# A change to a kernel

A Trainium2 kernel in raw Bass. Each change is traced through the code before it is run; then its result is given, and at the end why.

## The inputs

From the reference program:

~~~python
kernel_name = 'mk_seq_preln_d2_jaxref_r4_c357a1'
~~~

The reference program's inputs, by name, type and shape:

~~~text
L0_attn_x: float32 [4, 1024, 256]
L0_attn_Wp: float32 [256, 256]
L0_attn_bp: float32 [256]
L0_attn_Wq: float32 [256, 256]
L0_attn_bq: float32 [256]
L0_attn_Wk: float32 [256, 256]
L0_attn_bk: float32 [256]
L0_attn_Wv: float32 [256, 256]
L0_attn_bv: float32 [256]
L0_attn_Wo: float32 [256, 256]
L0_attn_bo: float32 [256]
L0_ffn_router_w: float32 [256, 8]
L0_ffn_router_b: float32 [8]
L0_ffn_expert_up: float32 [8, 1024, 256]
L0_ffn_expert_down: float32 [8, 256, 1024]
L1_attn_Wq: float32 [1024, 256]
L1_attn_Wk: float32 [1024, 256]
L1_attn_Wv: float32 [1024, 256]
L1_attn_Wa: float32 [1024, 256]
L1_attn_ba: float32 [1024]
L1_attn_Wb: float32 [16, 256]
L1_attn_bb: float32 [16]
L1_attn_Wg: float32 [16, 256]
L1_attn_bg: float32 [16]
L1_attn_WaR: float32 [1024, 256]
L1_attn_baR: float32 [1024]
L1_attn_Wo: float32 [256, 1024]
L1_attn_ln_w: float32 [256]
L1_attn_ln_b: float32 [256]
L1_ffn_w_gate: float32 [704, 256]
L1_ffn_w_up: float32 [704, 256]
L1_ffn_w_down: float32 [256, 704]
~~~

## The kernel

This version passes the check below. Parts that the changes do not touch are left out, as marked.

~~~python
from contextlib import ExitStack
import numpy as np
import concourse.bass as bass
from concourse import mybir
ALU = mybir.AluOpType
ACT = mybir.ActivationFunctionType
F32 = mybir.dt.float32
BF16 = mybir.dt.bfloat16
U32 = mybir.dt.uint32
AX = mybir.AxisListType.X
P = 128
D = 256
KD = D // P
# ... lines 14 to 24 left out
    def link(self, ins, apart=False):
# ... lines 26 to 57 left out
def attention_and_experts(nc, consts, wf, I):
    w, T, E, F = consts["experts"]
    x_in, wa, B, S, H = consts["attention"]
# ... lines 61 to 77 left out
    ZB = 6
    UB = 3
    XB = 3
    with ExitStack() as stack:
# ... lines 82 to 92 left out
        xring = early[:, 0:RING].rearrange("p (j d) -> p j d", d=D); up = m.sb("up", [P, UB, KD, F]); down = m.sb("down", [P, E * FB * D]); scr = m.sb("scr", [P, 7168])
# ... lines 94 to 96 left out
        up_rows = w["upT"].rearrange("e (k p) f -> p (e k) f", p=P)
# ... lines 98 to 127 left out
        padpos = m.sb("padpos", [P, E]); padidx = m.sb("padidx", [P, E], U32); where = m.sb("where", [1, 3, P], U32)
# ... lines 129 to 145 left out
        up_loaded = [m.sem(f"up_loaded{b}") for b in range(UB)]; zs_loaded = [m.sem(f"zs_loaded{b}") for b in range(ZB)]; sT_psum = m.sem("sT_psum"); sT_ready = m.sem("sT_ready"); up_psum = m.sem("up_psum"); h_ready = m.sem("h_ready")
# ... lines 147 to 160 left out
        def need(eng, sem, at):
            if at > 0:
                eng.wait_ge(sem, at)
        @block.sync
        def _(sp):
# ... lines 166 to 187 left out
                sp.dma_start(slot[P - 1:P, par, TB + 1, D:C3], slot[0:1, par, 1, D:C3]).then_inc(edges[b], 16)
                need(sp, qkv_ready, b * TB + TB)
                sp.dma_start(slot[1:P, par, 0, D:C3], slot[0:P - 1, par, TB, D:C3]).then_inc(edges[b], 16)
                sp.dma_start(slot[0:1, par, 0, D:C3], slot[P - 1:P, par, TB, D:C3]).then_inc(edges[b], 16)
            def store(n):
                need(sp, y_ready, n + 1)
                for u, j in enumerate(tiles_of(n)):
                    sp.dma_start(acc_rows[n // NP2, :, j, :], y[:, (n // 2) % 2, 2 * (n % 2) + u, :]).then_inc(stored[n % 4], 16)
            def load_down(e):
                sp.dma_start(down[:, e * EW:(e + 1) * EW].rearrange("p (k f) -> p k f", k=FB), w["downT"][e].rearrange("(k p) f -> p k f", p=P)).then_inc(w_loaded, 16)
            for s in STEPS:
                if s >= 0 and s + 4 < NPAIR:
                    load_x(s + 4)
                if here(s) and s % NP2 == NP2 - 1:
                    shift_edges(s // NP2)
                if here(s - 3) and s - 3 < NPAIR - 1:
                    store(s - 3)
            sp.wait_ge(av_ready, NPAIR)
            for e in range(E - 1):
# ... lines 207 to 213 stand in the diff
                sp.wait_ge(scattered[b], 16 * 2 * ST * ((GROUPS - b + XB - 1) // XB))
            def load_raw(k):
                src, rows_, cols, _, _ = items[k]
                if k >= 2:
                    sp.wait_ge(w_read, k - 1)
                sp.dma_start(raw[0:rows_, k % 2, 0:cols], src).then_inc(raw_loaded[k % 2], 16)
            FULL = 4 + PACE * len(items)
            def early_weights(n):
                if n == FULL:
                    sp.wait_ge(wT_ready, len(items))
                    sp.dma_start(ffw, packed).then_inc(w_loaded, 16)
                if n == FULL + 3:
                    sp.wait_ge(w_loaded, 16 * (E + 1))
                for dst, src in consts["early_loads"][n - FULL - 3:n - FULL - 2] if n >= FULL + 3 else []:
                    sp.dma_start(dst, src).then_inc(early_loaded, 16)
            for n in range(SLOT_TILES):
                if n % PACE == 0 and n // PACE < len(items):
                    load_raw(n // PACE)
                early_weights(n)
                if n >= ZB:
# ... lines 234 to 241 stand in the diff
        def _(pool):
            pc = Chain(pool, pool_chain)
            numbers = token[:].rearrange("p (b j) -> p b j", j=TB)
            pc.link(nc.gpsimd.memset(neg[:], -1.0))
            nc.gpsimd.iota(numbers[:, :, 0:TB - 1], [[S, B], [1, TB - 1]], base=1, channel_multiplier=TB).then_inc(made, 1)
            nc.gpsimd.iota(numbers[:, :, TB - 1], [[S, B]], base=0, channel_multiplier=TB).then_inc(made, 1)
            nc.gpsimd.iota(lane[:], [[0, 1]], base=0, channel_multiplier=1, allow_small_or_imprecise_dtypes=True).then_inc(made, 1)
            nc.gpsimd.iota(col[:], [[1, P]], base=0, channel_multiplier=0, allow_small_or_imprecise_dtypes=True).then_inc(made, 1)
            nc.gpsimd.iota(base[:], [[REGION, E]], base=0, channel_multiplier=0, allow_small_or_imprecise_dtypes=True).then_inc(made, 1)
            nc.gpsimd.iota(step[:], [[P, T // P]], base=0, channel_multiplier=0, allow_small_or_imprecise_dtypes=True).then_inc(made, 1)
            nc.gpsimd.iota(pad[:, D:D + 1].bitcast(U32), [[0, 1]], base=T, channel_multiplier=1).then_inc(made, 1)
            pool.wait_ge(rest_loaded, 16 * REST)
            def roots(s):
                need(pool, var_ready, s + 1)
                need(pool, z_ready, 2 * (s - 1))
                par = s % 2
                pc.link(nc.gpsimd.tensor_tensor(rstd[:, par, :], ve[:, par, :], mhalf[:].to_broadcast([P, 2]), ALU.pow))
                pc.link(nc.gpsimd.tensor_tensor(nb[:, par, :], mv[:, par, :, 0], rstd[:, par, :], ALU.mult))
                nc.gpsimd.tensor_tensor(nb[:, par, :], nb[:, par, :], neg[:, 0:2], ALU.mult).then_inc(rstd_ready, 1)
# ... lines 261 to 272 left out
            def scatter(g, half):
# ... lines 274 to 276 left out
                for s in range(half * ST // 2, (half + 1) * ST // 2):
                    for r in range(2):
                        nc.gpsimd.indirect_dma_start(slots[:], bass.IndirectOffsetOnAxis(ap=idx[:, b, r, s:s + 1], axis=0),
# ... lines 280 to 296 left out
            for n in range(SLOT_TILES):
# ... lines 298 to 301 left out
                nc.gpsimd.indirect_dma_start(acc[:], bass.IndirectOffsetOnAxis(ap=zs[:, n % ZB, D:D + 1].bitcast(U32), axis=0),
# ... lines 303 to 306 left out
        def _(dve):
# ... lines 308 to 486 left out
            nc.vector.tensor_copy(where[0:1, :, :], ps_tab.rearrange("p (c t) -> p c t", c=3)).then_inc(where_ready, 1)
# ... lines 488 to 523 left out
        def _(act):
# ... lines 525 to 535 left out
            def turned(s):
                need(act, zT_psum, s + 1)
                need(act, qkv_psum, 2 * (s - 1))
                nc.scalar.copy(zT[:, s % 2], ps_z[:].rearrange("p (k u t) -> p k u t", k=KD, u=2)).then_inc(zT_ready, 1)
# ... lines 540 to 543 left out
            def turned_out(n):
                need(act, oT_psum, n + 1)
                need(act, proj_psum, n - 1)
                nc.scalar.copy(oT[:, n % 2], ps_oT[:].rearrange("p (k u t) -> p k u t", k=KD, u=2)).then_inc(oT_ready, 1)
# ... lines 548 to 553 left out
            def turned_rows(g, half):
                need(act, zT2_psum, 2 * g + half + 1)
                need(act, logit_psum, g)
                nc.scalar.copy(zT2[:, :, 2 * half:2 * half + 2, :], ps_r[:].rearrange("p (k u t) -> p k u t", k=KD, u=2)).then_inc(zT2_ready, 1)
# ... lines 558 to 580 left out
            def copy_sT(n):
                act.wait_ge(sT_psum, n + 1)
                nc.scalar.copy(zsT[:, n % 2], ps_z[:, 0:D].rearrange("p (k t) -> p k t", k=KD)).then_inc(sT_ready, 1)
# ... lines 584 to 588 left out
            def turned_weights(k):
                _, rows_, cols, j, r = items[k]
                act.wait_ge(wT_psum, k + 1)
                if j < 2:
                    ins = nc.scalar.copy(guT[:, j, :, r * P:r * P + rows_], ps_w[:, 0:KD * P].rearrange("p (k t) -> p k t", k=KD)[:, :, 0:rows_])
                else:
                    nc.scalar.copy(downT[:, 0:4, r * P:(r + 1) * P], ps_w[:, 0:4 * P].rearrange("p (k t) -> p k t", k=4))
                    nc.scalar.copy(downT[:, 4, r * P:(r + 1) * P], ps_w[:, 4 * P:5 * P])
                    ins = nc.scalar.copy(downT[0:I - 5 * P, 5, r * P:(r + 1) * P], ps_w[0:I - 5 * P, 5 * P:6 * P])
                ins.then_inc(wT_ready, 1)
            act.wait_ge(pad_ready, 1)
            for e in range(E):
                at = act.value_load(padidx[0:1, e:e + 1], min_val=0, max_val=DUMP)
                act.dma_start(slots[bass.ds(at, P), :], pad[:]).then_inc(padded, 16)
# ... lines 603 to 612 left out
        def _(pe):
            mm, turn = nc.tensor.matmul, nc.tensor.transpose
            pe.wait_ge(loaded, 16 * LOADS)
            pe.wait_ge(made_dve, 2)
            def joined_weights():
# ... lines 618 to 622 left out
                for k in range(KD):
                    for lo, hi in ((0, 512), (512, C3)):
                        for i in range(KD):
                            ins = mm(ps_qkv[k][:, lo:hi], wpn[:, i, k * P:(k + 1) * P], win[:, i, lo:hi], start=(i == 0), stop=(i == KD - 1))
# ... lines 627 to 629 left out
                for lo, hi in ((0, 512), (512, C3)):
                    for i in range(KD):
                        ins = mm(ps_qkv[0][:, lo:hi], bpb[:, i, :], win[:, i, lo:hi], start=(i == 0), stop=(i == KD - 1))
# ... lines 633 to 640 left out
            def products(s, u):
# ... lines 642 to 646 left out
                for lo, hi in ((0, 512), (512, C3)):
                    for k in range(KD):
                        ins = mm(ps_qkv[u][:, lo:hi], zT[:, s % 2, k, u, :], wc[:, k, lo:hi], start=(k == 0), stop=(k == KD - 1))
                ins.then_inc(qkv_psum, 1)
            def turned_out(n):
                need(pe, av_ready, n + 1)
                need(pe, oT_ready, n)
                for k in range(KD):
                    for u in range(2):
                        for q_ in range(3):
                            ins = mm(ps_oT[:, (k * 2 + u) * P:(k * 2 + u + 1) * P], av[:, u, q_, k * P:(k + 1) * P], ident[:], start=(q_ == 0), stop=(q_ == 2))
                ins.then_inc(oT_psum, 1)
            def projected(n):
                need(pe, oT_ready, n + 1)
                need(pe, y_ready, n)
                for u in range(2):
                    for k in range(KD):
                        ins = mm(ps_o[:, u * D:(u + 1) * D], oT[:, n % 2, k, u, :], wo[:, k, :], start=(k == 0), stop=(k == KD - 1))
# ... lines 665 to 676 left out
            def logits(g):
                need(pe, zT2_ready, 2 * g + 2)
                for s in range(ST):
                    for k in range(KD):
                        ins = mm(ps_l[:, s * E:(s + 1) * E], zT2[:, k, s, :], rw[:, k, :], start=(k == 0), stop=(k == KD - 1))
                ins.then_inc(logit_psum, 1)
            def ranks(g):
# ... lines 684 to 686 left out
                mm(ps_k, tri[:], hsum[:, b].rearrange("p s e -> p (s e)"), start=True, stop=False)
                mm(ps_k, ones[:], before[:, b, 0:ST, :].rearrange("p s e -> p (s e)"), start=False, stop=True).then_inc(rank_psum, 1)
# ... lines 689 to 714 left out
            mm(ps_cnt, ones[:], before[:, (GROUPS - 1) % 2, ST, :], start=True, stop=True).then_inc(count_psum, 1)
            pe.wait_ge(table_ready, 1)
            for i in range(3):
                ins = mm(ps_tab[:, i * P:(i + 1) * P], table[:, i:i + 1], ident[:], start=True, stop=True)
# ... lines 719 to 722 left out
            def load_experts(n0):
                for n in range(n0, min(n0 + 2, SLOT_TILES)):
                    expert[n] = pe.value_load(where[0:1, 0, n:n + 1], min_val=0, max_val=(E - 1) * EW)
# ... lines 726 to 732 left out
            def up_half(n, j):
                pe.wait_ge(sT_ready, n + 1)
                pe.wait_ge(up_loaded[n % UB], 16 * (n // UB + 1))
                if n >= 1:
                    pe.wait_ge(h_ready, 2 * (n - 1) + j + 1)
                for f in range(HB):
                    for k in range(KD):
                        ins = nc.tensor.matmul(ps_up[j][:, f * P:(f + 1) * P], up[:, n % UB, k, (j * HB + f) * P:(j * HB + f + 1) * P], zsT[:, n % 2, k, :],
                                               start=(k == 0), stop=(k == KD - 1))
                ins.then_inc(up_psum, 1)
            def down_rows(n):
                if n >= 2:
                    pe.wait_ge(ye_ready, n - 1)
                for j in range(2):
                    pe.wait_ge(h_ready, 2 * n + j + 1)
                    for f in range(j * HB, (j + 1) * HB):
                        ins = nc.tensor.matmul(ps_dn[n % 2][:, 0:D], hT[:, n % 2, f, :], down[:, bass.ds(expert[n] + f * D, D)], start=(f == 0), stop=(f == FB - 1))
# ... lines 750 to 776 left out
C = 32
# ... lines 778 to 788 left out
    half = (row[:, None] // 64 == np.arange(2)[None, :]).astype(np.float32)
# ... lines 790 to 796 left out
def delta_and_feed_forward(nc, consts, out, T, I):
    w, x_out, B, S, H, DH = consts["delta"]
    DI = H * DH
    NHP = H // 2
    NCH = S // C
    NG = H // HG
# ... lines 803 to 807 left out
    with ExitStack() as stack:
# ... lines 809 to 812 left out
        wx, wo = consts["early_tiles"]
        wbg = m.sb("wbg", [P, KD, 2 * H])
        ba = m.sb("ba", [P, 2, DI]); bbg = m.sb("bbg", [P, 2 * H]); lnw = m.sb("lnw", [P, KD]); lnb = m.sb("lnb", [P, KD])
        x = m.sb("x", [P, D]); z = m.sb("z", [P, D]); xz = m.sb("xz", [P, D]); xn = m.sb("xn", [P, D]); xnT = m.sb("xnT", [P, 2, KD, P]); y = m.sb("y", [P, D])
        st = m.sb("st", [P, 2, 6]); mv = m.sb("mv", [P, 2, 2]); ve = m.sb("ve", [P, 2]); rstd = m.sb("rstd", [P, 2])
        sp = m.sb("sp", [P, 2, DI]); KT = m.sb("KT", [P, NHP, P]); QT = m.sb("QT", [P, NHP, P]); v = m.sb("v", [P, DI])
# ... lines 819 to 828 left out
        names = ("ready loaded x_loaded var_ready rstd_ready z_ready xz_ready xz_stored xn_ready xT_psum xT_ready a_psum a_ready sp_ready k_psum k_ready q_psum q_ready "
                 "bg_psum bg_ready bge_ready n_psum n_ready sig_ready scal_ready v_psum v_ready vn_ready g_psum g_ready prod_ready decay_ready e_done km_psum km_ready gram_psum gram_done "
                 "tt_ready chain pool_chain cleared w_psum w_ready u_psum u_ready ub_ready p_psum wr_ready ds_psum s_updated dr_psum r_updated "
                 "o_psum o_ready scaled rows_read oT_psum oT_ready out_psum out_ready added").split()
        (ready, loaded, x_loaded, var_ready, rstd_ready, z_ready, xz_ready, xz_stored, xn_ready, xT_psum, xT_ready, a_psum, a_ready, sp_ready, k_psum, k_ready, q_psum, q_ready,
         bg_psum, bg_ready, bge_ready, n_psum, n_ready, sig_ready, scal_ready, v_psum, v_ready, vn_ready, g_psum, g_ready, prod_ready, decay_ready, e_done, km_psum, km_ready, gram_psum, gram_done,
# ... lines 835 to 837 left out
        un = unit[:].rearrange("p (u c) -> p u c", u=3)
# ... lines 839 to 861 left out
        once = lambda i, g: i * NG + (g + 1)
        chunk_rows = lambda a, i, b: a[i * C + b * S:i * C + b * S + C, :]
        LOADS, READY = 7, 6
        LAST = NCH - 1
# ... lines 866 to 894 left out
        ps_z, ps_h, ps_y = un[:, 1], [Bp[:, 0:512], Bp[:, 512:1024]], un[:, 0]
        ps_g, ps_u = [A[:, 0:512], A[:, 512:1024]], [Cp[:], un[:, 2]]
# ... lines 897 to 905 left out
        def need(eng, sem, at):
            if at > 0:
                eng.wait_ge(sem, at)
# ... lines 909 to 911 left out
        def every_period(period):
            for i in range(-1, NCH):
                period(i, i % 2)
        def exists(n):
            return n < NCH
        def flags(i):
            return i >= 0, i + 1 < NCH, i + 2 < NCH, i >= 1
        block = stack.enter_context(nc.Block())
        @block.sync
        def _(sp_):
# ... lines 922 to 928 left out
            first = [(mhalf[:], consts["mhalf"]), (ident[:], consts["ident"]),
                     *[(dst[:, kk:kk + 1], w[name][kk * P:(kk + 1) * P].unsqueeze(1)) for dst, name in ((lnw, "ln_w"), (lnb, "ln_b")) for kk in range(KD)]]
# ... lines 931 to 941 left out
            def period(i, par):
                state, prepare, norm, put = flags(i)
                if norm:
                    residual(i + 2)
                    if i + 3 < NCH:
# ... lines 947 to 950 left out
            def load_trip(t):
                wait_added(sp_, LATE if ORDER[t] % 2 == 0 else NCH)
                sp_.dma_start(xs[:, t % XB], trip_rows(x_out, t)).then_inc(xs_loaded[t % XB], 16)
            sp_.wait_ge(v_psum, 2 * NCH)
# ... lines 955 to 968 left out
        def _(pool):
# ... lines 970 to 979 left out
            def scaled_values(i, par, g):
                need(pool, v_ready, i * 2 + (g // 2 + 1))
# ... lines 982 to 1052 left out
        def _(dve):
# ... lines 1054 to 1076 left out
            def add_bias(n, u):
                need(dve, a_psum, n * 4 + u + 1)
                cols = slice((u % 2) * 512, (u % 2 + 1) * 512)
                tt(sp[:, u // 2, cols], un[:, RATE_BANK[u]], ba[:, u // 2, cols], ALU.add).then_inc(a_ready, 1)
            def gates_in(n):
                need(dve, bg_psum, n + 1)
                tt(bg[:], un[:, 0, 0:2 * H], bbg[:], ALU.add).then_inc(bg_ready, 1)
# ... lines 1084 to 1087 left out
            def norms_of_keys(n):
                need(dve, n_psum, n + 1)
                nc.vector.tensor_scalar(ssm[:], un[:, 1, 0:H], 1e-24, None, ALU.max).then_inc(n_ready, 1)
            def products(n, par, rec, half):
                hs = slice(half * HB, (half + 1) * HB)
                need(dve, g_ready, n * 6 + ((2, 3), (6, 5))[rec][half])
                need(dve, q_ready, n * 2 + 2)
                need(dve, km_ready, (n - 1) * NG + 4)
                if half == 0:
                    need(dve, rows_read, n)
                up, down = places(eG, rec)[:, hs], places(eGn, rec)[:, hs]
                key, query = tokens(KT[:, hs]), tokens(QT[:, hs])
                FS_, FR_ = (FSl[:], FRl[:]) if half == 0 else (FSh[:, par], FRh[:, par])
                if rec == 0:
                    tt(tokens(FS_[:, :, 0, :]), up[:, :, :, 1:PL], key, ALU.mult)
                    tt(tokens(FS_[:, :, 1, :]), up[:, :, :, 0:C], key, ALU.mult)
                    tt(tokens(FS_[:, :, 2, :]), up[:, :, :, 1:PL], query, ALU.mult)
                else:
                    tt(tokens(FR_[:, :, 0, :]), up[:, :, :, 1:PL], key, ALU.mult)
                    tt(tokens(FR_[:, :, 1, :]), up[:, :, :, 1:PL], query, ALU.mult)
# ... lines 1108 to 1115 left out
            def gram_out(n, par, g):
                need(dve, gram_psum, once(n, GRAMS.index(g)))
                lo, hi = BANKS[GRAMS.index(g)]
                tt(gm[:, par, g], un[:, lo:hi + 1, 0:10 * C], mask[:].unsqueeze(1).to_broadcast([P, 2, 10 * C]), ALU.mult).then_inc(gram_done, 1)
            def triangle_in(n, par):
                need(dve, gram_done, n * NG + NG)
                need(dve, scal_ready, n + 1)
                need(dve, xz_ready, n + (2 if exists(n + 1) else 1))
# ... lines 1124 to 1137 left out
            def state_rows(i, g):
                need(dve, w_psum, once(i, g))
                need(dve, vn_ready, once(i, g))
                tt(W[:, 0], wu[:, :, 0], by_head(v[:, g * GW:(g + 1) * GW]), ALU.subtract).then_inc(w_ready, 1)
            def clipped(i, par, g):
                need(dve, p_psum, once(i, g))
# ... lines 1144 to 1148 left out
            def update(i, g, rec):
                need(dve, (ds_psum, dr_psum)[rec], once(i, g))
# ... lines 1151 to 1205 left out
            def period(i, par):
                state, prepare, norm, put = flags(i)
                n, pn = i + 1, 1 - par
# ... lines 1209 to 1211 left out
                if prepare:
                    products(n, pn, 0, 1)
# ... lines 1214 to 1226 left out
                if prepare:
                    products(n, pn, 1, 1)
# ... lines 1229 to 1234 left out
                if prepare:
                    products(n, pn, 0, 0)
                    gram_out(n, pn, 2)
# ... lines 1238 to 1241 left out
                if prepare:
                    products(n, pn, 1, 0)
# ... lines 1244 to 1247 left out
                if prepare:
                    gram_out(n, pn, 3)
                    decays(pn, 0)
                    decays(pn, 1)
# ... lines 1252 to 1257 left out
                if prepare:
                    gram_out(n, pn, 0)
                    gram_out(n, pn, 1)
                    triangle_in(n, pn)
# ... lines 1262 to 1317 left out
        def _(act):
            def copy_xT(n, par):
                need(act, xT_psum, n + 1)
                for kk in range(KD):
                    ins = nc.scalar.activation(xnT[:, par, kk, :], un[:, 1, kk * P:(kk + 1) * P], ACT.Identity, bias=lnb[:, kk:kk + 1], scale=lnw[:, kk:kk + 1])
                ins.then_inc(xT_ready, 1)
            def rate_exp(n, u):
                need(act, a_ready, n * 4 + u + 1)
                a = sp[:, u // 2, (u % 2) * 512:(u % 2 + 1) * 512]
                nc.scalar.activation(a, a, ACT.Exp, scale=-1.0).then_inc(e_done, 1)
            def rate_log(n, rec):
                need(act, e_done, n * 4 + 2 * rec + 2)
                nc.scalar.activation(sp[:, rec], sp[:, rec], ACT.Ln, bias=1.0).then_inc(sp_ready, 1)
            def keys(n, half):
                need(act, decay_ready, n)
                need(act, k_psum, n * 2 + half + 1)
                bank = un[:, 1 + half]
                dst = KT[:, half * HB:(half + 1) * HB]
                nc.scalar.copy(dst, bank.rearrange("p (h t) -> p h t", t=P))
                nc.scalar.activation(sq[:, half * HB:(half + 1) * HB], bank.rearrange("p (h t) -> p h t", t=P), ACT.Square).then_inc(k_ready, 1)
            def queries(n, half):
                need(act, q_psum, n * 2 + half + 1)
# ... lines 1340 to 1346 stand in the diff
            def growth(n, rec, part):
                need(act, tt_ready if rec else decay_ready, n)
                need(act, g_psum, n * 6 + GROWN[rec].index(part) + 3 * rec + 1)
                h0, h1 = GU[part]
                cols = slice(h0 * B * PL, h1 * B * PL)
                src = un[:, part, 0:(h1 - h0) * B * PL]
                nc.scalar.activation(eG[:, rec, cols], src, ACT.Exp)
                nc.scalar.activation(eGn[:, rec, cols], src, ACT.Exp, scale=-1.0).then_inc(g_ready, 1)
            def turned_keys(n, g):
                need(act, km_psum, once(n, g))
                nc.scalar.copy(Km[:, g].rearrange("p r j t -> p (r j t)"), un[:, KEY_BANK[g]]).then_inc(km_ready, 1)
            def solved(i, g, rec):
                need(act, u_psum, i * (2 * NG) + 2 * g + rec + 1)
                nc.scalar.copy(U[:, rec], wu[:, :, 2 + rec]).then_inc(u_ready, 1)
                if i == LAST:
                    return
                need(act, u_ready, i * (2 * NG) + 2 * g + rec + 1)
                if rec == 0:
                    need(act, dr_psum, i * NG + g)
                else:
                    need(act, ds_psum, once(i, g))
                for b in range(B):
                    ins = nc.scalar.copy(Ub[rows_of(b), :, :, b, :], U[rows_of(b), rec])
                ins.then_inc(ub_ready, 1)
            def outputs(i, g):
                need(act, o_psum, once(i, g))
                nc.scalar.copy(by_head(o[:, g % 2, :]), po[:, :, 1]).then_inc(o_ready, 1)
            def turned_outputs(i, g):
                need(act, oT_psum, once(i, g))
                bank = un[:, OUT_BANK[g]]
                nc.scalar.copy(oT[:, 2 * g:2 * g + 2, :], bank[:, 0:2 * P].rearrange("p (h t) -> p h t", t=P)).then_inc(oT_ready, 1)
            def result(i):
                need(act, out_psum, i + 1)
                wait_added(act, i)
                nc.scalar.copy(y[:], un[:, 0, 0:D]).then_inc(out_ready, 1)
            def copy_zT(t, p):
# ... lines 1383 to 1385 left out
                nc.scalar.copy(zqT[t % 2][:, 2 * p:2 * p + 2].rearrange("p u k t -> p (u k t)"), ps_z).then_inc(zT_ready, 1)
# ... lines 1387 to 1391 left out
            def copy_hT(n):
# ... lines 1393 to 1395 left out
                nc.scalar.copy(hqT[:, n % 2, 0:4, :], ps_h[0].rearrange("p (k t) -> p k t", k=4))
                nc.scalar.copy(hqT[:, n % 2, 4, :], ps_h[1][:, 0:P])
                nc.scalar.copy(hqT[0:I - 5 * P, n % 2, 5, :], ps_h[1][0:I - 5 * P, P:2 * P]).then_inc(hT_ready, 1)
# ... lines 1399 to 1414 left out
            def tile_out(n):
                t, u = divmod(n, UN)
                act.wait_ge(y_psum, n + 1)
                if t > 0:
                    act.wait_ge(stored[u], 16 * t)
                nc.scalar.copy(ys[:, u, :], ps_y[:, 0:D]).then_inc(y_ready, 1)
            def period(i, par):
                state, prepare, norm, put = flags(i)
                n, pn = i + 1, 1 - par
                if prepare:
                    for part in GROWN[0]:
                        growth(n, 0, part)
                if put:
                    turned_outputs(i - 1, 3)
                if prepare:
                    keys(n, 0)
                    keys(n, 1)
                if state and i < LAST:
                    turned_keys(i, 3)
                if i == LAST:
                    nc.scalar.preload_act_table_set("silu_and_others")
                if prepare:
                    queries(n, 0)
# ... lines 1438 to 1443 stand in the diff
                    growth(n, 1, 1)
                if state:
                    solved(i, 0, 1)
                    outputs(i, 0)
                if prepare:
                    growth(n, 1, 0)
                if norm:
                    copy_xT(i + 2, par)
                if state:
                    solved(i, 1, 0)
                if norm:
                    rate_exp(i + 2, 0)
                if state:
                    solved(i, 1, 1)
                    outputs(i, 1)
                if norm:
                    rate_exp(i + 2, 1)
                    rate_log(i + 2, 0)
                if i == LAST:
# ... lines 1463 to 1478 left out
                if norm:
                    rate_exp(i + 2, 2)
                if state:
                    solved(i, 3, 0)
                    turned_outputs(i, 2)
                if norm:
                    rate_exp(i + 2, 3)
                if i == LAST:
                    copy_zT(0, 0)
                if state:
                    solved(i, 3, 1)
                if i == LAST:
                    copy_zT(0, 1)
                if prepare:
                    values(n, 0)
                    turned_keys(n, 1)
                if state:
                    outputs(i, 3)
                if prepare:
# ... lines 1498 to 1505 stand in the diff
            copy_xT(0, 0)
            for u in range(4):
                rate_exp(0, u)
            rate_log(0, 0)
            rate_log(0, 1)
            every_period(period)
            for n in range(NT):
                t, u = divmod(n, UN)
                more = t + 1 < TRIPS
                silus(n, 0)
                if n == 0:
                    turned_outputs(LAST, 3)
                if n >= 2:
                    copy_hT(n - 2)
                if u == 2 and more:
                    z_above(t + 1)
                silus(n, 1)
                if n == 0:
                    result(LAST)
# ... lines 1525 to 1537 left out
        def _(pe):
            mm = nc.tensor.matmul
            def turn_x(n):
                need(pe, xn_ready, n + 1)
                need(pe, g_ready, (n - 1) * 6 + 5)
                for kk in range(KD):
                    ins = nc.tensor.transpose(un[:, 1, kk * P:(kk + 1) * P], xn[:, kk * P:(kk + 1) * P], ident[:])
                ins.then_inc(xT_psum, 1)
            def rates(n, par, u, kk):
                if kk == 0 and u == 0:
                    need(pe, xT_ready, n + 1)
                    need(pe, g_ready, (n - 1) * 6 + 6)
                elif kk == 0 and u == 1:
                    need(pe, gram_done, once(n - 1, 0))
                elif kk == 0:
                    need(pe, a_ready, n * 4 + (1, 3)[u - 2])
                    need(pe, gram_done, once(n - 1, 1))
                    need(pe, out_ready, n - 2)
                bank, cols = un[:, RATE_BANK[u]], slice((u % 2) * 512, (u % 2 + 1) * 512)
                ins = mm(bank, xnT[:, par, kk, :], wx[:, kk, u // 2, cols], start=(kk == 0), stop=(kk == KD - 1))
                if kk == KD - 1:
                    ins.then_inc(a_psum, 1)
            def turned(bank, par, j, half):
                for hp in range(HB):
                    for kk in range(KD):
                        col = (half * HB + hp) * P
                        ins = mm(bank[:, hp * P:(hp + 1) * P], wx[:, kk, j, col:col + P], xnT[:, par, kk, :], start=(kk == 0), stop=(kk == KD - 1))
                return ins
            def keys(n, par, half):
                need(pe, g_ready, n * 6 + 2 + half)
                turned(un[:, 1 + half], par, 2, half).then_inc(k_psum, 1)
            def queries(n, par, half):
                need(pe, k_ready, n * 2 + half + 1)
                turned(un[:, 1 + half], par, 3, half).then_inc(q_psum, 1)
            def values(n, par, half, kk):
                if kk == 0 and half == 0:
# ... lines 1574 to 1582 stand in the diff
                need(pe, km_ready, (n - 1) * NG + 4)
                need(pe, g_ready, n * 6 + 1)
                for kk in range(KD):
                    ins = mm(un[:, 0, 0:2 * H], xnT[:, par, kk, :], wbg[:, kk, :], start=(kk == 0), stop=(kk == KD - 1))
                ins.then_inc(bg_psum, 1)
            def norms_of_keys(n, half):
                if half == 0:
                    need(pe, q_ready, n * 2 + 1)
                    need(pe, k_ready, n * 2 + 2)
                for hp in range(half * HB, (half + 1) * HB):
                    for b in range(B):
                        ins = mm(un[rows_of(b), 1, 2 * hp:2 * hp + 2], sq[:, hp, rows_of(b)], sel[:], start=True, stop=True)
                if half == 1:
                    ins.then_inc(n_psum, 1)
            def growth(n, rec, part):
                need(pe, sp_ready, n * 2 + rec + 1)
                if rec == 0:
                    if part == 0:
# ... lines 1601 to 1607 stand in the diff
                    need(pe, bg_ready, n + 1)
                elif part == 1:
# ... lines 1610 to 1615 stand in the diff
                    ins = mm(bank[:, (hp - h0) * B * PL:(hp - h0 + 1) * B * PL], sp[:, rec, hp * P:(hp + 1) * P], cum[:], start=True, stop=True)
                ins.then_inc(g_psum, 1)
            def gram(n, par, g):
                k = GRAMS.index(g)
                lo, hi = BANKS[k]
                need(pe, prod_ready, n * 4 + (2 if k < 2 else 4))
                if k == 0:
                    need(pe, g_ready, n * 6 + 5)
                else:
                    need(pe, gram_done, once(n, k - 1))
                    if k == 1:
                        need(pe, g_ready, n * 6 + 6)
                    if k < 3 and exists(n + 1):
                        need(pe, a_ready, (n + 1) * 4 + k)
                for rec in range(2):
                    for b, q_, j in heads:
                        f, hp, rw = feat(q_), g * HJ + j, rows_of(b)
                        F, kinds, first = (FSof, 3, 0) if rec == 0 else (FRof, 2, HJ * C)
                        out = un[rw, (lo, hi)[q_], 0:kinds * 4 * C].rearrange("p (k c) -> p k c", k=kinds)[:, :, first + j * C:first + (j + 1) * C]
                        ins = mm(out, KmT[f, rec, hp, rw], F(par, hp)[f, :, rw], start=True, stop=True)
                ins.then_inc(gram_psum, 1)
            def turned_keys(n, g):
                bank = un[:, KEY_BANK[g]]
                if g == 0:
                    need(pe, gram_done, once(n, 3))
                elif g == 1:
                    if exists(n + 1):
                        need(pe, a_ready, (n + 1) * 4 + 4)
                    need(pe, out_ready, n - 1)
                elif g == 2:
                    need(pe, gram_done, once(n, 3))
                    need(pe, oT_ready, once(n - 1, 2))
                else:
                    need(pe, oT_ready, n * NG)
                    if exists(n + 1):
# ... lines 1651 to 1657 left out
            def state_rows(i, par, g):
                need(pe, scaled, once(i, g))
                need(pe, u_ready, i * (2 * NG) + 2 * g)
                for rec in range(2):
                    for b, q_, j in heads:
                        f, hp, rw = feat(q_), g * HJ + j, rows_of(b)
                        F = (FSof, FRof)[rec](par, hp)
                        ins = mm(wu[rw, q_, rec, j], F[f, 0, rw], M[f, rec, hp, b, :], start=True, stop=True)
                ins.then_inc(w_psum, 1)
            def state_predicted(i, par, g):
                need(pe, o_ready, i * NG + g)
                for b, q_, j in heads:
                    f, hp, rw = feat(q_), g * HJ + j, rows_of(b)
                    mm(po[rw, q_, 0, j], FSof(par, hp)[f, 1, rw], M[f, 0, hp, b, :], start=(j == 0), stop=False, skip_group_check=True)
            def state_outputs(i, par, g):
                for b, q_, j in heads:
                    f, hp, rw = feat(q_), g * HJ + j, rows_of(b)
                    mm(po[rw, q_, 1, j], FSof(par, hp)[f, 2, rw], M[f, 0, hp, b, :], start=False, stop=False, skip_group_check=True)
                    ins = mm(po[rw, q_, 1, j], FRof(par, hp)[f, 1, rw], M[f, 1, hp, b, :], start=False, stop=False, skip_group_check=True)
                if g == 1:
                    ins.then_inc(rows_read, 1)
            def solve(i, g, rec):
                need(pe, (w_ready, wr_ready)[rec], once(i, g))
                if g == 0 and rec == 0:
                    need(pe, tt_ready, i + 1)
                for b, q_, j in heads:
                    rw = rows_of(b)
                    ins = mm(wu[rw, q_, 2 + rec, j], TT[rw, of_solve(g, q_, rec, j), :], W[rw, rec, q_, j], start=True, stop=True)
                ins.then_inc(u_psum, 1)
            def inner_predicted(i, par, g):
                need(pe, u_ready, i * (2 * NG) + 2 * g + 1)
                for b, q_, j in heads:
                    rw = rows_of(b)
                    ins = mm(po[rw, q_, 0, j], gm[rw, par, g, q_, (4 + j) * C:(5 + j) * C], U[rw, 0, q_, j], start=False, stop=True, skip_group_check=True)
                ins.then_inc(p_psum, 1)
            def inner_outputs(i, par, g, rec):
# ... lines 1694 to 1696 left out
                for b, q_, j in heads:
                    rw = rows_of(b)
                    ins = mm(po[rw, q_, 1, j], gm[rw, par, g, q_, (first + j) * C:(first + 1 + j) * C], U[rw, rec, q_, j], start=False, stop=(rec == 1), skip_group_check=True)
                if rec == 1:
                    ins.then_inc(o_psum, 1)
            def state_update(i, g, rec):
                need(pe, ub_ready, i * (2 * NG) + 2 * g + rec + 1)
                need(pe, km_ready, once(i, g))
                if rec == 0:
                    need(pe, r_updated, i * NG + g)
                else:
                    need(pe, s_updated, once(i, g))
                for q_ in range(2):
                    for j in range(HJ):
                        ins = mm(Cp[feat(q_), j * B * DH:(j + 1) * B * DH], Km[:, g, rec, j, DH * q_:DH * (q_ + 1)],
                                 Ub[:, q_, j].rearrange("p b e -> p (b e)"), start=True, stop=True)
                ins.then_inc((ds_psum, dr_psum)[rec], 1)
            def turned_outputs(i, g):
                bank = un[:, OUT_BANK[g]]
                need(pe, o_ready, once(i, g))
                if g == 3:
                    if exists(i + 2):
                        need(pe, g_ready, (i + 2) * 6 + 1)
                    elif exists(i + 1):
                        need(pe, km_ready, once(i + 1, 1))
                    else:
                        need(pe, out_ready, i)
                elif g > 0:
                    need(pe, oT_ready, once(i, g - 1))
                elif exists(i + 1):
# ... lines 1727 to 1732 stand in the diff
            def result(i, part):
                if part == 0:
                    need(pe, oT_ready, (i + 1) * NG)
                    if exists(i + 2):
                        need(pe, gram_done, once(i + 2, 1))
                for hp in (2 * part, 2 * part + 1):
                    ins = mm(un[:, 0, 0:D], oT[:, hp, :], wo[:, hp, :], start=(hp == 0), stop=(hp == NHP - 1))
                if part == 3:
                    ins.then_inc(out_psum, 1)
            def transpose_z(t, p):
                if t == 0:
                    pe.wait_ge(v_ready, 2 * NCH)
                pe.wait_ge(qz_ready, t + 1)
                need(pe, zT_ready, t * 2 + p)
                for u in (2 * p, 2 * p + 1):
                    for k in range(KD):
                        col = ((u - 2 * p) * KD + k) * P
                        ins = nc.tensor.transpose(ps_z[:, col:col + P], qz[:, u, k * P:(k + 1) * P], ident[:])
                ins.then_inc(zT_psum, 1)
            def gate_up(n, j):
# ... lines 1753 to 1758 left out
                else:
                    pe.wait_ge(oT_ready, once(LAST, 2))
                for g, bank in ((0, ps_g[j]), (1, ps_u[j])):
                    for k in range(KD):
                        ins = mm(bank[:, 0:HI], zqT[t % 2][:, u, k, :], guT[:, g, k, j * HI:(j + 1) * HI], start=(k == 0), stop=(k == KD - 1))
# ... lines 1764 to 1771 left out
            def down(n):
                pe.wait_ge(hT_ready, n + 1)
                need(pe, y_ready, n)
                mm(ps_y[:, 0:D], ident[:], xs[:, (n // UN) % XB, n % UN, :], start=True, stop=False)
                for k in range(IC):
                    width = min(P, I - k * P)
                    ins = mm(ps_y[:, 0:D], hqT[0:width, n % 2, k, :], downT[0:width, k, :], start=False, stop=(k == IC - 1))
                ins.then_inc(y_psum, 1)
            def period(i, par):
                state, prepare, norm, put = flags(i)
                n, pn = i + 1, 1 - par
                carry = state and i < LAST
                if prepare:
                    for part in GROWN[0]:
                        growth(n, 0, part)
                if put:
                    turned_outputs(i - 1, 3)
                if prepare:
                    keys(n, pn, 0)
                    keys(n, pn, 1)
                if carry:
                    turned_keys(i, 3)
                if prepare:
                    queries(n, pn, 0)
                    queries(n, pn, 1)
                if state:
                    solve(i, 0, 0)
                if prepare:
# ... lines 1800 to 1806 stand in the diff
                    inner_predicted(i, par, 0)
                if carry:
                    state_update(i, 0, 0)
                if prepare:
                    growth(n, 1, 2)
                    growth(n, 1, 1)
                if state:
                    solve(i, 0, 1)
                    inner_outputs(i, par, 0, 0)
                if prepare:
                    growth(n, 1, 0)
                if state:
                    inner_outputs(i, par, 0, 1)
                if norm:
                    turn_x(i + 2)
                if state:
                    state_rows(i, par, 1)
                if carry:
                    state_update(i, 0, 1)
                if state:
# ... lines 1827 to 1834 left out
                if prepare:
                    gram(n, pn, 2)
                if state:
                    inner_predicted(i, par, 1)
                if carry:
                    state_update(i, 1, 0)
                if norm:
                    rates(i + 2, par, 1, 0)
                if state:
                    solve(i, 1, 1)
                    inner_outputs(i, par, 1, 0)
                if norm:
                    rates(i + 2, par, 1, 1)
                if prepare:
                    gram(n, pn, 3)
                if state:
                    inner_outputs(i, par, 1, 1)
                if carry:
                    state_update(i, 1, 1)
                if state:
                    state_rows(i, par, 2)
                if put:
# ... lines 1857 to 1866 stand in the diff
                    result(i - 1, 2)
                if state:
                    solve(i, 2, 0)
                    state_outputs(i, par, 2)
                if put:
                    result(i - 1, 3)
                if state:
                    inner_predicted(i, par, 2)
                if carry:
                    state_update(i, 2, 0)
                if state:
                    turned_outputs(i, 0)
                if norm:
                    rates(i + 2, par, 2, 0)
                if state:
                    solve(i, 2, 1)
                    inner_outputs(i, par, 2, 0)
                    turned_outputs(i, 1)
                if norm:
                    rates(i + 2, par, 2, 1)
# ... lines 1887 to 1900 left out
                    turned_outputs(i, 2)
                    inner_predicted(i, par, 3)
                if norm:
                    rates(i + 2, par, 3, 1)
                if carry:
                    state_update(i, 3, 0)
                if i == LAST:
                    transpose_z(0, 0)
                if prepare:
                    values(n, pn, 0, 0)
                if state:
                    solve(i, 3, 1)
                    inner_outputs(i, par, 3, 0)
                if i == LAST:
                    transpose_z(0, 1)
                if prepare:
                    values(n, pn, 0, 1)
                    turned_keys(n, 1)
                if state:
                    inner_outputs(i, par, 3, 1)
# ... lines 1921 to 1928 stand in the diff
                    state_predicted(n, pn, 0)
            pe.wait_ge(ready, 16 * READY)
            turn_x(0)
            pe.wait_ge(early_loaded, 16 * len(consts["early_loads"]))
            for u in range(4):
                for kk in range(KD):
                    rates(0, 0, u, kk)
            pe.wait_ge(loaded, 16 * LOADS)
            every_period(period)
            for n in range(NT):
                t, u = divmod(n, UN)
                turn = u == 3 and t + 1 < TRIPS
                gate_up(n, 0)
                if n == 0:
                    turned_outputs(LAST, 3)
                if n >= 2:
                    transpose_h(n - 2)
                gate_up(n, 1)
                if n == 0:
                    for part in range(4):
# ... lines 1949 to 1958 left out
def fp4_feed_forward(nc, x_in, consts, w, x_out, T, I):
    with ExitStack() as stack:
        lw, _, _, _, H, DH = consts["delta"]
        DI, NHP = H * DH, H * DH // P
        held = Scope(nc, stack, "early")
        early = held.sb("buffer", [P, 24 * D + 24 * (D + 2)])
        wx = early[:, 0:KD * 5 * DI].rearrange("p (k j n) -> p k j n", k=KD, j=5)
        wo = early[:, KD * 5 * DI:KD * 5 * DI + NHP * D].rearrange("p (k d) -> p k d", d=D)
        consts["early"] = (early, held.sem("loaded"))
        consts["early_tiles"] = (wx, wo)
        consts["early_loads"] = [(wx[:, :, j], lw[n].rearrange("(k p) n -> p k n", p=P)) for j, n in enumerate(("WaT", "WaRT", "WkT", "WqT", "WvT"))]
# ... lines 1970 to 1973 left out
def build(nc, a, out):
    B, S, _ = _OUT
# ... lines 1976 to 2011 left out
~~~

## The check

Each version is built for the chip and then run in the instruction-level simulator with its race detector on. The run must end, and the outputs must be finite and agree with the reference within bounds. A version can fail by a data race, a semaphore race, a deadlock, NaN or inf, wrong values, a read of memory that it has not written, or a refusal by the build. The simulator fills memory that was never written with NaN and refuses most reads of bytes that still belong to an earlier tile.

## Change 1, to the kernel above

~~~diff
--- before.py
+++ after.py
@@ -207,7 +207,12 @@
                 load_down(e)
             store(NPAIR - 1)
             load_down(E - 1)
+            def load_up(n):
+                which = sp.value_load(where[0:1, 2, n:n + 1], min_val=0, max_val=(E - 1) * KD)
+                sp.dma_start(up[:, n % UB], up_rows[:, bass.ds(which, KD), :]).then_inc(up_loaded[n % UB], 16)
             sp.wait_ge(where_ready, 1)
+            for n in range(UB):
+                load_up(n)
             sp.wait_ge(cleared, 32)
             sp.wait_ge(padded, 16 * E)
             for b in range(XB):
@@ -234,8 +239,7 @@
                     sp.wait_ge(added[(n - ZB) % 2], 16 * ((n - ZB) // 2 + 1))
                 if n >= UB:
                     sp.wait_ge(up_psum, 2 * (n - UB) + 2)
-                which = sp.value_load(where[0:1, 2, n:n + 1], min_val=0, max_val=(E - 1) * KD)
-                sp.dma_start(up[:, n % UB], up_rows[:, bass.ds(which, KD), :]).then_inc(up_loaded[n % UB], 16)
+                    load_up(n)
                 row = sp.value_load(where[0:1, 1, n:n + 1], min_val=0, max_val=DUMP)
                 sp.dma_start(zs[:, n % ZB, :], slots[bass.ds(row, P), :]).then_inc(zs_loaded[n % ZB], 16)
         @block.gpsimd
@@ -1340,7 +1344,7 @@
                 nc.scalar.copy(QT[:, half * HB:(half + 1) * HB], un[:, 1 + half].rearrange("p (h t) -> p h t", t=P)).then_inc(q_ready, 1)
             def values(n, half):
                 need(act, v_psum, n * 2 + half + 1)
-                nc.scalar.copy(v[:, half * 512:(half + 1) * 512], un[:, 1]).then_inc(v_ready, 1)
+                nc.scalar.copy(v[:, half * 512:(half + 1) * 512], un[:, 1 + half]).then_inc(v_ready, 1)
             def gate_exp(n):
                 need(act, bg_ready, n + 1)
                 nc.scalar.activation(nsig[:], bg[:], ACT.Exp, scale=-1.0).then_inc(bge_ready, 1)
@@ -1438,6 +1442,7 @@
                     queries(n, 1)
                 if state:
                     solved(i, 0, 0)
+                    values(i, 1)
                 if prepare:
                     gate_exp(n)
                     growth(n, 1, 2)
@@ -1498,8 +1503,6 @@
                     turned_keys(n, 2)
                 if norm:
                     rate_log(i + 2, 1)
-                if prepare:
-                    values(n, 1)
             act.wait_ge(ready, 16 * READY)
             nc.scalar.preload_act_table_set("natural_log_exp_and_others")
             act.wait_ge(cleared, 1)
@@ -1574,9 +1577,12 @@
                     need(pe, km_ready, once(n, 0))
                     need(pe, wr_ready, (n - 1) * NG + 2)
                 elif kk == 0:
-                    need(pe, v_ready, n * 2 + 1)
                     need(pe, wr_ready, (n - 1) * NG + 4)
-                ins = mm(un[:, 1], xnT[:, par, kk, :], wx[:, kk, 4, half * 512:(half + 1) * 512], start=(kk == 0), stop=(kk == KD - 1))
+                    if exists(n + 1):
+                        need(pe, q_ready, (n + 1) * 2 + 2)
+                    else:
+                        need(pe, km_ready, once(n, 2))
+                ins = mm(un[:, 1 + half], xnT[:, par, kk, :], wx[:, kk, 4, half * 512:(half + 1) * 512], start=(kk == 0), stop=(kk == KD - 1))
                 if kk == KD - 1:
                     ins.then_inc(v_psum, 1)
             def gates(n, par):
@@ -1601,7 +1607,7 @@
                         need(pe, a_ready, n * 4 + 4)
                         need(pe, km_ready, (n - 1) * NG + 2)
                     elif part == 1:
-                        need(pe, v_ready, n * 2)
+                        need(pe, v_ready, n * 2 - 1)
                     else:
                         need(pe, km_ready, (n - 1) * NG + 3)
                 elif part == 0:
@@ -1610,6 +1616,7 @@
                     need(pe, n_ready, n + 1)
                 else:
                     need(pe, q_ready, n * 2 + 2)
+                    need(pe, v_ready, n * 2)
                 h0, h1 = GU[part]
                 bank = un[:, part]
                 for hp in range(h0, h1):
@@ -1727,6 +1734,7 @@
                     need(pe, gram_done, once(i + 1, 3))
                 else:
                     need(pe, km_ready, once(i, 2))
+                    need(pe, v_ready, 2 * NCH)
                 for j in range(HJ):
                     ins = nc.tensor.transpose(bank[:, j * P:(j + 1) * P], o[:, g % 2, j * P:(j + 1) * P], ident[:])
                 ins.then_inc(oT_psum, 1)
@@ -1800,7 +1808,9 @@
                     gates(n, pn)
                     norms_of_keys(n, 0)
                 if state:
+                    values(i, par, 1, 0)
                     state_outputs(i, par, 0)
+                    values(i, par, 1, 1)
                 if prepare:
                     norms_of_keys(n, 1)
                 if state:
@@ -1857,10 +1867,9 @@
                     result(i - 1, 0)
                 if prepare:
                     gram(n, pn, 0)
+                    gram(n, pn, 1)
                 if put:
                     result(i - 1, 1)
-                if prepare:
-                    gram(n, pn, 1)
                 if state:
                     state_predicted(i, par, 2)
                 if put:
@@ -1921,8 +1930,6 @@
                 if prepare:
                     state_rows(n, pn, 0)
                     turned_keys(n, 2)
-                    values(n, pn, 1, 0)
-                    values(n, pn, 1, 1)
                 if carry:
                     state_update(i, 3, 1)
                 if prepare:
~~~

### Trace

1. The diff, hunk by hunk.
 - sync, first kernel: `load_up(n)` is defined after `load_down(E - 1)`. It is called for n = 0..2 right after `where_ready`, ahead of the `cleared`, `padded` and `scattered` waits. It touches `where`, `up` and `up_loaded`.
 - sync, slot loop: the up load now runs only for n >= UB.
 - act `values`: the source becomes `un[:, 1 + half]`, so half 1 is in bank 2.
 - act `period`: `values(i, 1)` follows `solved(i, 0, 0)`, and the old `values(n, 1)` at the period's end goes.
 - PE `values`: half 1 drops `v_ready` and gains `q_ready` or `km_ready`; its bank becomes `1 + half`.
 - PE `growth`: rec 0 part 1 waits `v_ready` n*2-1; rec 1 part 2 also waits `v_ready` n*2.
 - PE `turned_outputs`: the last chunk's g = 0 also waits `v_ready` 2*NCH.
 - PE `period`: `values(i, par, 1, kk)` go around `state_outputs(i, par, 0)`; `gram(n, pn, 1)` moves ahead of `result(i - 1, 1)`; the old half-1 calls go.

2. Does `load_up` read `where` before it is written? `where` is written by the vector `tensor_copy` that carries `.then_inc(where_ready, 1)`, and sync waits 1 before the first `value_load`. The row is index 2, as before. Bounds 0..(E-1)*KD plus KD rows stay inside E*KD.

3. Slot counts of `up`. n = 0,1,2 fill slots 0,1,2, each `up_loaded` going to 16. At n = 3, sync waits `up_psum` 2, meaning both halves of tile 0 are done, then loads slot 0 to 32. PE waits 16*(n//3+1): 16 for n = 0, 32 for n = 3. Each tile is loaded once. Could the early load overwrite another use of `up`? Printed users are only `up_half` and the loads, and `up` has its own `m.sb`. Any view of it in lines 94 to 127 is left out.

4. Half-1 counts. Period -1 runs `values(0, 0)`: `v_psum` 1. Period 0 runs `values(0, 1)`: 2, then `values(1, 0)`: 3. Period i gives 2i+2, then 2i+3. Period LAST runs only half 1: 2*NCH. Act copies in the same order with waits 2n+half+1, so `v_ready` follows. `scaled_values` waits 2i+1 for g 0,1 and 2i+2 for g 2,3, which still name the right halves.

5. Is bank 2 free when `values(i, 1)` writes? Its users in period i ahead of that write are `growth(n, 0, 2)`, `keys(n, 1)` and `queries(n, 1)` with n = i+1. The new wait is `q_ready` (i+1)*2+2, reached when act has copied both query halves. For i = 0 that is 4. For LAST there is no next chunk; `km_ready` 4*LAST+3 marks the copy of `turned_keys(LAST, 2)`. That g's waits (`oT_ready` of g 2, the last gram) and `growth` part 2's old wait on that same count agree with its bank being 2. The bank tables themselves are left out. Free on both paths.

6. Who next overwrites bank 2 before act copies it? `growth(n, 1, 2)` waits `v_ready` 2n = 2i+2, exactly this copy. Grams come after that growth, and `turned_outputs(i, 0)` waits `gram_done` of chunk i+1. In LAST there is no growth, so that output got `v_ready` 2*NCH. `gate_up` follows `transpose_z`, whose t = 0 also waits 2*NCH. Every next writer is covered.

7. The half-1 accumulation is split by `state_outputs`, which writes `po` only. The Trainium skill's PSUM page says a starting matmul clears written-bits over its own bank and quadrants, so a bank-2 start between kk 0 and kk 1 would hurt. `gates` (bank 0) and `norms_of_keys` (bank 1) are not bank 2 and stand outside the pair. The sum stays whole.

8. Bank 1: `growth(n, 0, 1)` now waits 2n-1, the count after `values(n-1, 0)`. For n = 0 it is -1 and skipped; for n = 1 it is 1. Half 1 is no longer in bank 1, so one fewer is right.

9. Is `xnT[:, par]` still chunk i's when read a period later? `copy_xT(i + 2, par)` overwrites that parity in the same period. Act waits `xT_psum` i+3, raised by `turn_x(i + 2)`, which PE issues after `values(i, par, 1, 1)`. The TensorE page states matmuls start and complete in program order, and act itself has already waited `v_psum` 2i+2. The overwrite comes after the read. `wx` is likewise held: sync's later loads wait `v_psum` 2*NCH, which now includes the moved matmul.

10. `v` columns 512 to 1023: the act copy follows `v_psum`, whose matmul waited `wr_ready` (i-1)*4+4, after the vector reads of chunk i-1's g 3. For i = 0 it is 0.

11. Cycle check. PE's `values(i, 1)` needs act's `queries(n, 1)`, which act issues before `solved(i, 0, 0)`. That copy needs `solve(i, 0, 0)`, issued on PE before `values`. Its chain needs `vn_ready` for g 0, which of `v_ready` needs only 2i+1. PE's `growth(n, 1, 2)` needs act's `values`, which precedes act's own `growth`. No printed edge goes back. Where pool calls `scaled_values(i, 2)` is left out.

12. `gram(n, pn, 1)` is k = 3, given the order 2,3,0,1, and waits `gram_done` of k = 2. Vector does `gram_out(n, pn, 0)` then 1. The passed-over `result(i - 1, 1)` has no wait and no increment, so nothing vector needs is delayed. k = 3 already fell between parts of the bank-0 result sum, so the interleaving is the same kind and that sum keeps its bits.

13. Forecast: no printed fault. The riskiest new access is the half-1 value matmul in bank 2, closed by `need(pe, q_ready, (n + 1) * 2 + 2)` before it and `need(pe, v_ready, n * 2)` after it. What remains is unseen: pool's order and aliases of `up`. A pass is expected.

Verdict before the run: it passes the check (chance of passing: 83 in 100).

### Result

The version passed the check.

## Why change 1 passed

A near version failed with a data race:

~~~text
PsumBankConflict: PSUM bank conflict (core 0): PE WRITE(da_unit) and the earlier Activation READ(da_unit) both use PSUM bank 7, partitions 0-31, and nothing orders them: the earlier instruction is Activation instruction #2987 and engine PE is only synchronized with Activation instructions through #2986.
Prior Instruction I-29909 : ACT TensorCopy wait:S[da_km_psum]>=127 out=[dt.float32@da_Km_set+1024:[[2048, 128], [1, 512]]] in=[dt.float32@da_unit_set+1024:[[1536, 128], [1, 512]]]  update:S[da_km_ready]++1
[cut]
~~~

From that version to this one:

~~~diff
--- before.py
+++ after.py
@@ -1581,4 +1581,6 @@
                     if exists(n + 1):
                         need(pe, q_ready, (n + 1) * 2 + 2)
+                    else:
+                        need(pe, km_ready, once(n, 2))
                 ins = mm(un[:, 1 + half], xnT[:, par, kk, :], wx[:, kk, 4, half * 512:(half + 1) * 512], start=(kk == 0), stop=(kk == KD - 1))
                 if kk == KD - 1:
~~~

The place most easily broken is the half-1 value matmul, now in `un[:, 1 + half]`, bank index 2 of `un`, a period later than before. For chunks with a successor, `need(pe, q_ready, (n + 1) * 2 + 2)` makes PE wait for ACT's second query copy out of that bank. The last chunk has no such copy, so `need(pe, km_ready, once(n, 2))` must order the write after ACT's copy of `turned_keys(LAST, 2)`.

The near version lacked that `else`. Its message names an ACT copy with `S[da_km_psum]>=127`, reading `da_unit` from element 1024 = 2 * 512, so bank index 2. With NG = 4, `once(31, 2)` = 31*4 + 3 = 127, so n = 31, g = 2; the message calls the physical bank 7. PE was synchronized through #2986 and the copy is #2987. The PE instruction is cut off; it is likely `values(LAST, 1)`, since only that wait differs.

After the write, `need(pe, v_ready, n * 2)` in `growth` and `need(pe, v_ready, 2 * NCH)` in `turned_outputs` hold the next writers until ACT has copied the values.

The deciding rule comes from the message: two engines on one PSUM bank and partitions must be ordered. The Trainium skill's PSUM page says the chip does not arbitrate such a collision. On a chip: not run.

The trace in hindsight. The forecast was right. Step 5 decided it: it named both branches and the count 4*LAST+3, which is 127 for LAST = 31. Step 5 rested on bank tables left out; the near message settles that `turned_keys` with g = 2 uses bank index 2. Step 6 likewise took its next writers without the `OUT_BANK` and `BANKS` values. Step 3 left aliases of `up` open, step 11 the place of pool's `scaled_values` call, and step 12 took the bank-0 sum as undisturbed by `gram(n, pn, 1)` without the printed `BANKS`; the pass settles these for the simulator only.

To carry over. When a PSUM write moves to another bank and a later trip, find that bank's previous reader on the last trip separately, because the reader whose wait serves the middle trips may not exist there.
